# Finer pieces for the first weight load and the last output, a broadcast warm-up operand, and a reordered, unrolled second phase in a raw-Bass two-layer LoRA FFN kernel

A Trainium2 kernel in raw Bass, reviewed for correctness before it was run.

## The reference

~~~python
import numpy as np
import jax
import jax.numpy as jnp
def _softmax(x, axis=-1):
    return jax.nn.softmax(x, axis=axis)
def _gelu(x):
    return jax.nn.gelu(x, approximate=True)
def _silu(x):
    return jax.nn.silu(x)
def _sigmoid(x):
    return jax.nn.sigmoid(x)
def _layernorm(x, axis=-1, eps=1e-05):
    m = jnp.mean(x, axis=axis, keepdims=True)
    v = jnp.var(x, axis=axis, keepdims=True)
    return (x - m) / jnp.sqrt(v + eps)
def _scatter_add(tgt, idx, src, axis=0):
    return tgt.at[idx].add(src)
def _segment_sum(src, seg, n):
    return jax.ops.segment_sum(src, seg, n)
kernel_name = 'mk_adaln_ffn_d1_seqx_r8_a8d7c8'
def setup_inputs(seed: int=0):
    np.random.seed(seed)
    _w = jnp.asarray
    def _rec_inputs():
        import jax
        import jax.numpy as jnp
        _rk = jax.random.key(seed)
        x = -0.000125 + 0.9999 * jax.random.normal(jax.random.fold_in(_rk, 1), (8, 128, 512), jnp.float32)
        _lenS = 128 - jax.random.randint(jax.random.fold_in(_rk, 7), (8,), 0, max(1, 128 // 4) + 1, jnp.int32)
        _lenS2 = 128 - jax.random.randint(jax.random.fold_in(_rk, 8), (8,), 0, max(1, 128 // 4) + 1, jnp.int32)
        itok_B_0_7 = jax.random.randint(jax.random.fold_in(_rk, 11), (8,), 0, 8, jnp.int32)
        return (x, itok_B_0_7)
    x, itok_B_0_7 = _rec_inputs()
    def _L0_cond_setup():
        import jax, jax.numpy as jnp
        import numpy as np
        TOP_K = 2
        LANG_BIAS = 5.0
        SCALING = 32.0 / 16.0
        LANGUAGE_PAD_ID = -1
        key = jax.random.key(seed)
        ks = jax.random.split(key, 6)
        B, T, D, O, E, R = (4, 256, 512, 512, 8, 16)
        x = jax.random.normal(ks[0], (B, T, D), dtype=jnp.float32)
        language_ids = jax.random.randint(ks[1], (B,), 0, E).astype(jnp.int64)
        W = jax.random.normal(ks[2], (O, D), dtype=jnp.float32) * (1.0 / np.sqrt(D))
        Wr = jax.random.normal(ks[3], (E, D), dtype=jnp.float32) * (1.0 / np.sqrt(D))
        A = jax.random.normal(ks[4], (E, R, D), dtype=jnp.float32) * (1.0 / np.sqrt(D))
        Bm = jax.random.normal(ks[5], (O, R), dtype=jnp.float32) * 0.0
        Bm = jnp.broadcast_to(Bm, (E, O, R)) + jax.random.normal(ks[5], (E, O, R), dtype=jnp.float32) * 0.02
        return {'x': x, 'language_ids': language_ids, 'W': W, 'Wr': Wr, 'A': A, 'B': Bm}
    _L0_cond_all = _L0_cond_setup()
    _L0_cond_in = {k: v for k, v in _L0_cond_all.items() if k in ('W', 'Wr', 'A', 'B')}
    del _L0_cond_all
    def _L0_ffn_setup():
        import jax, jax.numpy as jnp
        import numpy as np
        NUM_EXPERTS = 8
        TOP_K = 2
        RANK = 16
        LORA_ALPHA = 32
        SCALING = LORA_ALPHA / RANK
        key = jax.random.key(seed)
        ks = jax.random.split(key, 6)
        B, S, D_IN, D_OUT = (4, 256, 512, 512)
        x = jax.random.normal(ks[0], (B, S, D_IN), dtype=jnp.float32)
        W_base = jax.random.normal(ks[1], (D_OUT, D_IN), dtype=jnp.float32) * 0.02
        b_base = jax.random.normal(ks[2], (D_OUT,), dtype=jnp.float32) * 0.02
        W_router = jax.random.normal(ks[3], (NUM_EXPERTS, D_IN), dtype=jnp.float32) * 0.02
        A = jax.random.normal(ks[4], (NUM_EXPERTS, RANK, D_IN), dtype=jnp.float32) * 0.02
        Bm = jax.random.normal(ks[5], (D_OUT, RANK), dtype=jnp.float32) * 0.02
        Bm = jnp.broadcast_to(Bm, (NUM_EXPERTS, D_OUT, RANK)) * jnp.arange(1, NUM_EXPERTS + 1, dtype=jnp.float32)[:, None, None] * 0.2
        return {'x': x, 'W_base': W_base, 'b_base': b_base, 'W_router': W_router, 'A': A, 'B': Bm}
    _L0_ffn_all = _L0_ffn_setup()
    _L0_ffn_in = {k: v for k, v in _L0_ffn_all.items() if k in ('W_base', 'b_base', 'W_router', 'A', 'B')}
    del _L0_ffn_all
    return {'x': x, 'itok_B_0_7': itok_B_0_7, 'L0_cond_W': _L0_cond_in['W'], 'L0_cond_Wr': _L0_cond_in['Wr'], 'L0_cond_A': _L0_cond_in['A'], 'L0_cond_B': _L0_cond_in['B'], 'L0_ffn_W_base': _L0_ffn_in['W_base'], 'L0_ffn_b_base': _L0_ffn_in['b_base'], 'L0_ffn_W_router': _L0_ffn_in['W_router'], 'L0_ffn_A': _L0_ffn_in['A'], 'L0_ffn_B': _L0_ffn_in['B']}
def reference(x, itok_B_0_7, L0_cond_W, L0_cond_Wr, L0_cond_A, L0_cond_B, L0_ffn_W_base, L0_ffn_b_base, L0_ffn_W_router, L0_ffn_A, L0_ffn_B):
    import jax
    import jax.numpy as jnp
    def _L0_cond_ref(x, language_ids, W, Wr, A, B):
        import jax, jax.numpy as jnp
        import numpy as np
        TOP_K = 2
        LANG_BIAS = 5.0
        SCALING = 32.0 / 16.0
        LANGUAGE_PAD_ID = -1
        base = jnp.einsum('btd,od->bto', x, W)
        E = Wr.shape[0]
        logits = jnp.einsum('btd,ed->bte', x.astype(jnp.float32), Wr.astype(jnp.float32))
        expert_targets = language_ids
        valid = expert_targets >= 0
        tgt = jnp.where(valid, expert_targets, 0)
        bias = jax.nn.one_hot(tgt, E, dtype=logits.dtype) * LANG_BIAS
        bias = jnp.where(valid[:, None], bias, 0.0)
        logits = logits + bias[:, None, :]
        topw, topi = jax.lax.top_k(logits, TOP_K)
        weights = jax.nn.softmax(topw, axis=-1)
        gates = jnp.sum(jax.nn.one_hot(topi, E, dtype=weights.dtype) * weights[..., None], axis=-2)
        gates = gates.astype(x.dtype)
        h = jnp.einsum('btd,erd->bter', x, A)
        lora_out = jnp.einsum('bter,bte,eor->bto', h, gates, B)
        return base + SCALING * lora_out
    def _L0_ffn_ref(x, W_base, b_base, W_router, A, B):
        import jax, jax.numpy as jnp
        import numpy as np
        NUM_EXPERTS = 8
        TOP_K = 2
        RANK = 16
        LORA_ALPHA = 32
        SCALING = LORA_ALPHA / RANK
        bs, seq, d_in = x.shape
        T = bs * seq
        xf = x.reshape(T, d_in)
        base = xf @ W_base.T + b_base
        logits = xf @ W_router.T
        rw, sel = jax.lax.top_k(logits, TOP_K)
        rw = jax.nn.softmax(rw, axis=-1)
        onehot = jax.nn.one_hot(sel, NUM_EXPERTS, dtype=rw.dtype)
        w = jnp.einsum('tk,tke->te', rw, onehot)
        h = jnp.einsum('td,erd->ter', xf, A)
        lora = jnp.einsum('ter,te,eor->to', h, w, B) * SCALING
        return (base + lora).reshape(bs, seq, -1)
    x = x + _L0_ffn_ref(_L0_cond_ref(x, itok_B_0_7, L0_cond_W, L0_cond_Wr, L0_cond_A, L0_cond_B), L0_ffn_W_base, L0_ffn_b_base, L0_ffn_W_router, L0_ffn_A, L0_ffn_B)
    return x
_drawn_inputs = setup_inputs
def setup_inputs(seed=0):
    import zlib
    import numpy as np
    out = dict(_drawn_inputs(seed))
    spreads = {}
    factors = {'L0_cond_Wr': 7.535, 'L0_ffn_b_base': 3.134}
    for name, (base, spread) in spreads.items():
        noise = np.random.default_rng([zlib.crc32(name.encode()), seed]).standard_normal(out[name].shape)
        drawn = base * np.exp(spread * noise) if base else spread * noise
        out[name] = jnp.asarray(drawn.astype(out[name].dtype))
    for name, factor in factors.items():
        out[name] = (out[name] * factor).astype(out[name].dtype)
    return out
~~~

## The kernel before

This version passed the check below.

~~~python
import concourse.bass as bass
from concourse import mybir
from contextlib import ExitStack
P = 128
D = 512
KC = D // P
E = 8
R = 16
ER = E * R
NB = 8
TOKENS = NB * P
HALVES = 2
HT = TOKENS // HALVES
TILES = HT // P
SM = ER + E
CW = 2 * SM + D
M2W = SM + D
RA = M2W // 2
RB = M2W - RA
S1W = D + ER
NS = S1W // P
LANG_BIAS = 5.0
WARMUPS = 9
def adaln_ffn(nc: bass.Bass, s1_d, xt_d, m1_d, m2b_d, b2_d, bias_d, ids_d, out_d):
    f32, f32r = mybir.dt.float32, mybir.dt.float32r
    i32, u32 = mybir.dt.int32, mybir.dt.uint32
    ALU = mybir.AluOpType
    ACT = mybir.ActivationFunctionType
    with ExitStack() as ctx:
        def sb(name, shape, dt):
            return ctx.enter_context(nc.sbuf_tensor(name, shape, dt))
        def sem(name):
            return ctx.enter_context(nc.semaphore(name))
        s1 = sb("s1", [P, KC, S1W + RA], f32)
        m2b = sb("m2b", [P, KC, RB], f32)
        m1 = sb("m1", [P, KC, SM], f32)
        b2 = sb("b2", [P, D], f32)
        xt = sb("xt", [P, HALVES, KC, HT], f32)
        bias = sb("bias", [P, KC], f32)
        ids = sb("ids", [P, NB], i32)
        s1_h, s1_l = sb("s1_h", [P, KC, S1W + RA], f32r), sb("s1_l", [P, KC, S1W + RA], f32r)
        m2b_h, m2b_l = sb("m2b_h", [P, KC, RB], f32r), sb("m2b_l", [P, KC, RB], f32r)
        b2_h, b2_l = sb("b2_h", [P, D], f32r), sb("b2_l", [P, D], f32r)
        xt_h, xt_l = sb("xt_h", [P, HALVES, KC, HT], f32r), sb("xt_l", [P, HALVES, KC, HT], f32r)
        cw_h, cw_l = sb("cw_h", [P, NS, CW], f32r), sb("cw_l", [P, NS, CW], f32r)
        gt_h, gt_l = sb("gt_h", [P, 2, HALVES, HT], f32r), sb("gt_l", [P, 2, HALVES, HT], f32r)
        ident = sb("ident", [P, P], f32)
        warm = sb("warm", [P, HT], f32r)
        iota_i = sb("iota_i", [P, E], i32)
        iota = sb("iota", [P, E], f32)
        lang = sb("lang", [P, NB, E], f32)
        logit = sb("logit", [P, TILES, E], f32)
        top = sb("top", [P, TILES, E], f32)
        place = sb("place", [P, TILES, E], u32)
        diff = sb("diff", [P, TILES], f32)
        expd = sb("expd", [P, TILES], f32)
        den = sb("den", [P, TILES], f32)
        pair = sb("pair", [P, TILES, 2], f32)
        hot = sb("hot", [P, TILES, 2, E], f32)
        hotw = sb("hotw", [P, TILES, 2, E], f32)
        gate = sb("gate", [P, TILES, E], f32)
        gated = sb("gated", [P, TILES, ER], f32)
        result = sb("result", [P, KC, HALVES, HT], f32)
        ps = ctx.enter_context(nc.psum_tensor("ps", [P, 8, 512], f32))
        BANK_B = (5, 6, 7, 0, 1)
        BANK_SMALL = 2
        BANK_Z = (6, 7, 0, 1)
        BANK_T = (BANK_Z[3], BANK_SMALL)
        small = ps[:, BANK_SMALL:BANK_SMALL + TILES, :]
        in_s1 = [sem(f"in_s1_{k}") for k in range(KC)]
        in_m2b, in_m1, in_b2 = sem("in_m2b"), sem("in_m1"), sem("in_b2")
        in_bias, in_ids = sem("in_bias"), sem("in_ids")
        in_x = [sem(f"in_x_{h}") for h in range(HALVES)]
        warm_set = sem("warm_set")
        ident_set = sem("ident_set")
        iota_set = sem("iota_set")
        s1_hi, s1_lo = sem("s1_hi"), sem("s1_lo")
        m2b_hi, m2b_lo = sem("m2b_hi"), sem("m2b_lo")
        m1_hi, m1_lo = sem("m1_hi"), sem("m1_lo")
        b2_hi, b2_lo = sem("b2_hi"), sem("b2_lo")
        x_hi, x_lo = sem("x_hi"), sem("x_lo")
        a_done, b_done = sem("a_done"), sem("b_done")
        a_hi, a_lo = sem("a_hi"), sem("a_lo")
        b_hi, b_lo = sem("b_hi"), sem("b_lo")
        small1_done = sem("small1_done")
        small2_done = sem("small2_done")
        exp_in, exp_out = sem("exp_in"), sem("exp_out")
        gated_done = sem("gated_done")
        t_done = sem("t_done")
        t_hi, t_lo = sem("t_hi"), sem("t_lo")
        z_done = sem("z_done")
        z_out = sem("z_out")
        stored = sem("stored")
        dve_step = sem("dve_step")
        block = ctx.enter_context(nc.Block())
        @block.sync
        def _(sp):
            for k in range(KC):
                sp.dma_start(s1[:, k, :], s1_d[k]).then_inc(in_s1[k], 16)
            sp.dma_start(m2b[:], m2b_d).then_inc(in_m2b, 16)
            sp.dma_start(m1[:], m1_d).then_inc(in_m1, 16)
            for h in range(HALVES):
                sp.dma_start(xt[:, h], xt_d[h]).then_inc(in_x[h], 16)
                if h == 0:
                    sp.dma_start(ids[:], ids_d).then_inc(in_ids, 16)
            sp.dma_start(b2[:], b2_d).then_inc(in_b2, 16)
            sp.dma_start(bias[:], bias_d).then_inc(in_bias, 16)
            for n in range(HALVES * KC):
                h, j = n // KC, n % KC
                sp.wait_ge(z_out, n + 1)
                sp.dma_start(out_d[h, j], result[:, j, h, :]).then_inc(stored, 16)
            sp.wait_ge(stored, 16 * HALVES * KC)
        @block.gpsimd
        def _(pool):
            nc.gpsimd.memset(ident[:], 0.0).then_inc(ident_set, 1)
            nc.gpsimd.iota(iota_i[:], [[1, E]], base=0, channel_multiplier=0).then_inc(iota_set, 1)
            pool.wait_ge(ident_set, 1)
            nc.gpsimd.affine_select(out=ident[:], in_=ident[:], compare_op=ALU.not_equal, fill=1.0, base=0,
                                    pattern=[[-1, P]], channel_multiplier=1).then_inc(ident_set, 1)
        @block.scalar
        def _(act):
            def hi_x(h, k):
                if k == 0:
                    act.wait_ge(in_x[h], 16)
                nc.scalar.copy(xt_h[:, h, k, :], xt[:, h, k, :]).then_inc(x_hi, 1)
            def hi_round_b(d):
                act.wait_ge(b_done, d + 1)
                nc.scalar.copy(cw_h[:, d, SM + RA:], ps[:, BANK_B[d], 0:RB]).then_inc(b_hi, 1)
            def exponential(n):
                act.wait_ge(exp_in, n + 1)
                nc.scalar.activation(expd[:], diff[:], ACT.Exp).then_inc(exp_out, 1)
            def hi_gated(n, h, layer):
                act.wait_ge(t_done, n + 1)
                nc.scalar.copy(gt_h[:, layer, h, :], ps[:, BANK_T[layer], :]).then_inc(t_hi, 1)
            for k in range(KC):
                act.wait_ge(in_s1[k], 16)
                nc.scalar.copy(s1_h[:, k, :], s1[:, k, :]).then_inc(s1_hi, 1)
            act.wait_ge(in_m2b, 16)
            nc.scalar.copy(m2b_h[:], m2b[:]).then_inc(m2b_hi, 1)
            for d in range(NS):
                act.wait_ge(a_done, d + 1)
                nc.scalar.copy(cw_h[:, d, SM:SM + RA], ps[:, d, 0:RA]).then_inc(a_hi, 1)
            act.wait_ge(in_m1, 16)
            nc.scalar.copy(cw_h[:, 0:KC, 0:SM], m1[:]).then_inc(m1_hi, 1)
            for k in range(KC):
                hi_x(0, k)
                hi_round_b(k)
            hi_round_b(KC)
            for k in range(KC):
                hi_x(1, k)
            act.wait_ge(in_b2, 16)
            nc.scalar.copy(b2_h[:], b2[:]).then_inc(b2_hi, 1)
            n = 0
            for h in range(HALVES):
                for layer in range(2):
                    exponential(n)
                    hi_gated(n, h, layer)
                    n += 1
        @block.vector
        def _(dve):
            steps = [0]
            def then(instruction):
                steps[0] += 1
                instruction.then_inc(dve_step, 1)
                dve.wait_ge(dve_step, steps[0])
            def lo(out, whole, hi):
                return nc.vector.tensor_tensor(out, whole, hi.bitcast(f32), ALU.subtract)
            def lo_x(h, k):
                if k == 0:
                    dve.wait_ge(in_x[h], 16)
                dve.wait_ge(x_hi, KC * h + k + 1)
                lo(xt_l[:, h, k, :], xt[:, h, k, :], xt_h[:, h, k, :]).then_inc(x_lo, 1)
            def lo_round_b(d):
                dve.wait_ge(b_done, d + 1)
                dve.wait_ge(b_hi, d + 1)
                lo(cw_l[:, d, SM + RA:], ps[:, BANK_B[d], 0:RB], cw_h[:, d, SM + RA:]).then_inc(b_lo, 1)
            def gates(n, h, layer):
                c = SM * layer
                if layer == 0:
                    dve.wait_ge(small1_done, TILES * (h + 1))
                    then(nc.vector.scalar_tensor_tensor(logit[:], lang[:, TILES * h:TILES * (h + 1), :], LANG_BIAS,
                                                        small[:, :, c + ER:c + SM], ALU.mult, ALU.add))
                else:
                    dve.wait_ge(small2_done, TILES * (h + 1))
                    then(nc.vector.tensor_copy(logit[:], small[:, :, c + ER:c + SM]))
                for i in range(TILES):
                    last = nc.vector.max(top[:, i, :], logit[:, i, :])
                    if i < TILES - 1:
                        last.then_inc(dve_step, 1)
                        steps[0] += 1
                then(last)
                nc.vector.tensor_tensor(diff[:], top[:, :, 1], top[:, :, 0], ALU.subtract).then_inc(exp_in, 1)
                for i in range(TILES):
                    last = nc.vector.max_index(place[:, i, :], top[:, i, :], logit[:, i, :])
                    if i < TILES - 1:
                        last.then_inc(dve_step, 1)
                        steps[0] += 1
                then(last)
                then(nc.vector.tensor_tensor(
                    hot[:], iota[:].unsqueeze(1).unsqueeze(1).to_broadcast([P, TILES, 2, E]),
                    place[:, :, 0:2].unsqueeze(3).to_broadcast([P, TILES, 2, E]), ALU.is_equal))
                dve.wait_ge(exp_out, n + 1)
                then(nc.vector.tensor_scalar(den[:], expd[:], 0.5, 0.5, ALU.mult, ALU.add))
                then(nc.vector.reciprocal(pair[:, :, 0], den[:]))
                then(nc.vector.tensor_tensor(pair[:, :, 1], pair[:, :, 0], expd[:], ALU.mult))
                then(nc.vector.tensor_tensor(hotw[:], hot[:], pair[:].unsqueeze(3).to_broadcast([P, TILES, 2, E]),
                                             ALU.mult))
                then(nc.vector.tensor_tensor(gate[:], hotw[:, :, 0, :], hotw[:, :, 1, :], ALU.add))
                if n:
                    dve.wait_ge(t_done, n)
                nc.vector.tensor_tensor(
                    gated[:].rearrange("p t (e r) -> p t e r", e=E),
                    small[:, :, c:c + ER].rearrange("p t (e r) -> p t e r", e=E),
                    gate[:].unsqueeze(3).to_broadcast([P, TILES, E, R]), ALU.mult).then_inc(gated_done, 1)
            def lo_gated(n, h, layer):
                dve.wait_ge(t_done, n + 1)
                dve.wait_ge(t_hi, n + 1)
                lo(gt_l[:, layer, h, :], ps[:, BANK_T[layer], :], gt_h[:, layer, h, :]).then_inc(t_lo, 1)
            def finish(h, j):
                dve.wait_ge(z_done, KC * h + j + 1)
                nc.vector.scalar_tensor_tensor(result[:, j, h, :], ps[:, BANK_Z[j], :], bias[:, j:j + 1],
                                               xt[:, h, j, :], ALU.add, ALU.add).then_inc(z_out, 1)
            nc.vector.memset(warm[:].bitcast(f32), 0.0).then_inc(warm_set, 1)
            for k in range(KC):
                dve.wait_ge(in_s1[k], 16)
                dve.wait_ge(s1_hi, k + 1)
                lo(s1_l[:, k, :], s1[:, k, :], s1_h[:, k, :]).then_inc(s1_lo, 1)
            dve.wait_ge(in_m2b, 16)
            dve.wait_ge(m2b_hi, 1)
            lo(m2b_l[:], m2b[:], m2b_h[:]).then_inc(m2b_lo, 1)
            for d in range(NS):
                dve.wait_ge(a_done, d + 1)
                dve.wait_ge(a_hi, d + 1)
                lo(cw_l[:, d, SM:SM + RA], ps[:, d, 0:RA], cw_h[:, d, SM:SM + RA]).then_inc(a_lo, 1)
            dve.wait_ge(in_m1, 16)
            dve.wait_ge(m1_hi, 1)
            lo(cw_l[:, 0:KC, 0:SM], m1[:], cw_h[:, 0:KC, 0:SM]).then_inc(m1_lo, 1)
            for k in range(KC):
                lo_x(0, k)
                lo_round_b(k)
            lo_round_b(KC)
            dve.wait_ge(iota_set, 1)
            then(nc.vector.tensor_copy(iota[:], iota_i[:]))
            dve.wait_ge(in_ids, 16)
            then(nc.vector.tensor_tensor(lang[:], ids[:].unsqueeze(2).to_broadcast([P, NB, E]),
                                         iota[:].unsqueeze(1).to_broadcast([P, NB, E]), ALU.is_equal))
            for k in range(KC):
                lo_x(1, k)
            dve.wait_ge(in_b2, 16)
            dve.wait_ge(b2_hi, 1)
            lo(b2_l[:], b2[:], b2_h[:]).then_inc(b2_lo, 1)
            gates(0, 0, 0)
            lo_gated(0, 0, 0)
            gates(1, 0, 1)
            lo_gated(1, 0, 1)
            dve.wait_ge(in_bias, 16)
            finish(0, 0)
            gates(2, 1, 0)
            for j in range(1, KC):
                finish(0, j)
            lo_gated(2, 1, 0)
            gates(3, 1, 1)
            lo_gated(3, 1, 1)
            for j in range(KC):
                finish(1, j)
        @block.tensor
        def _(pe):
            def product(out, lhs, rhs, start, stop, again=False):
                nc.tensor.matmul(out, lhs[0], rhs[0], start=start, stop=False, skip_group_check=again)
                nc.tensor.matmul(out, lhs[0], rhs[1], start=False, stop=False, skip_group_check=again)
                return nc.tensor.matmul(out, lhs[1], rhs[0], start=False, stop=stop, skip_group_check=again)
            def weight(k, d):
                return [t[:, k, d * P:(d + 1) * P] for t in (s1_h, s1_l)]
            def m2a(k):
                return [t[:, k, S1W:] for t in (s1_h, s1_l)]
            def small_sums(h, i):
                for k in range(KC):
                    if h == 0 and i == 0 or h == 1 and i == 1:
                        pe.wait_ge(x_lo, KC * h + k + 1)
                    last = product(ps[:, BANK_SMALL + i, 0:2 * SM],
                                   [t[:, h, k, i * P:(i + 1) * P] for t in (xt_h, xt_l)],
                                   [t[:, k, 0:2 * SM] for t in (cw_h, cw_l)], k == 0, k == KC - 1)
                last.then_inc(small1_done, 1)
            def z_part(h, j):
                for k in range(KC):
                    product(ps[:, BANK_Z[j], :],
                            [t[:, k, 2 * SM + j * P:2 * SM + (j + 1) * P] for t in (cw_h, cw_l)],
                            [t[:, h, k, :] for t in (xt_h, xt_l)], k == 0, False)
            def z_lora1(h, j):
                product(ps[:, BANK_Z[j], :],
                        [t[:, KC, 2 * SM + j * P:2 * SM + (j + 1) * P] for t in (cw_h, cw_l)],
                        [t[:, 0, h, :] for t in (gt_h, gt_l)], False, False)
            def z_lora2(h, j):
                product(ps[:, BANK_Z[j], :], [t[:, j * P:(j + 1) * P] for t in (b2_h, b2_l)],
                        [t[:, 1, h, :] for t in (gt_h, gt_l)], False, True).then_inc(z_done, 1)
            def transposes(n, layer):
                pe.wait_ge(gated_done, n + 1)
                for i in range(TILES):
                    last = nc.tensor.transpose(ps[:, BANK_T[layer], i * P:(i + 1) * P], gated[:, i, :], ident[:])
                last.then_inc(t_done, 1)
            def small_lora(n, h):
                pe.wait_ge(t_lo, n + 1)
                for i in range(TILES):
                    product(ps[:, BANK_SMALL + i, SM:2 * SM], [t[:, 0, h, i * P:(i + 1) * P] for t in (gt_h, gt_l)],
                            [t[:, KC, SM:2 * SM] for t in (cw_h, cw_l)], False, True, again=True).then_inc(small2_done, 1)
            pe.wait_ge(warm_set, 1)
            for _ in range(WARMUPS):
                nc.tensor.matmul(ps[:, BANK_B[2], :], warm[:, 0:P], warm[:], start=True, stop=True)
            for k in range(KC):
                pe.wait_ge(s1_hi, k + 1)
                if k < KC - 1:
                    for d in range(NS):
                        nc.tensor.matmul(ps[:, d, 0:RA], weight(k, d)[0], m2a(k)[0], start=k == 0, stop=False)
                    pe.wait_ge(s1_lo, k + 1)
                    for d in range(NS):
                        nc.tensor.matmul(ps[:, d, 0:RA], weight(k, d)[0], m2a(k)[1], start=False, stop=False)
                        nc.tensor.matmul(ps[:, d, 0:RA], weight(k, d)[1], m2a(k)[0], start=False, stop=False)
                else:
                    pe.wait_ge(s1_lo, k + 1)
                    for d in range(NS):
                        product(ps[:, d, 0:RA], weight(k, d), m2a(k), False, True).then_inc(a_done, 1)
            pe.wait_ge(m2b_lo, 1)
            for d in range(NS):
                if BANK_B[d] < NS:
                    pe.wait_ge(a_lo, BANK_B[d] + 1)
                for k in range(KC):
                    last = product(ps[:, BANK_B[d], 0:RB], weight(k, d), [t[:, k, :] for t in (m2b_h, m2b_l)],
                                   k == 0, k == KC - 1)
                last.then_inc(b_done, 1)
            pe.wait_ge(a_lo, NS)
            pe.wait_ge(m1_lo, 1)
            for i in range(TILES):
                if i == TILES - 1:
                    pe.wait_ge(b_lo, 1)
                small_sums(0, i)
            for h in range(HALVES):
                n = 2 * h
                if h == 0:
                    pe.wait_ge(b_lo, NS)
                for j in (0, 1):
                    if h == 1:
                        pe.wait_ge(z_out, j + 1)
                    z_part(h, j)
                if h == 0:
                    pe.wait_ge(ident_set, 2)
                else:
                    pe.wait_ge(z_out, KC)
                transposes(n, 0)
                z_part(h, 2)
                small_lora(n, h)
                z_part(h, 3)
                z_lora1(h, 0)
                z_lora1(h, 1)
                transposes(n + 1, 1)
                z_lora1(h, 2)
                z_lora1(h, 3)
                if h == 0:
                    for i in (1, 2, 3):
                        small_sums(1, i)
                    pe.wait_ge(t_lo, 2)
                    small_sums(1, 0)
                    pe.wait_ge(b2_lo, 1)
                pe.wait_ge(t_lo, n + 2)
                for j in range(KC):
                    z_lora2(h, j)
def kernel(x, itok_B_0_7, L0_cond_W, L0_cond_Wr, L0_cond_A, L0_cond_B, L0_ffn_W_base, L0_ffn_b_base, L0_ffn_W_router,
           L0_ffn_A, L0_ffn_B):
    import numpy as np
    import concourse.bacc as bacc
    from concourse.bass_utils import run_bass_kernel_spmd
    def chunks(a):
        return a.reshape(KC, P, a.shape[1]).transpose(1, 0, 2)
    f = np.asarray
    x, w1, w2 = f(x), f(L0_cond_W), f(L0_ffn_W_base)
    b1t = f(L0_cond_B).transpose(1, 0, 2).reshape(D, ER)
    a1t = f(L0_cond_A).reshape(ER, D).T
    a2t = f(L0_ffn_A).reshape(ER, D).T
    m2t = np.concatenate([a2t, f(L0_ffn_W_router).T, w2.T], axis=1)
    arrays = {
        "s1": np.concatenate([w1, b1t, m2t[:, :RA]], axis=1).reshape(KC, P, S1W + RA),
        "xt": x.reshape(HALVES, HT, KC, P).transpose(0, 3, 2, 1),
        "m1": chunks(np.concatenate([a1t, f(L0_cond_Wr).T], axis=1)),
        "m2b": chunks(m2t[:, RA:]),
        "b2": f(L0_ffn_B).transpose(0, 2, 1).reshape(ER, D),
        "bias": f(L0_ffn_b_base).reshape(KC, P).T,
        "ids": np.broadcast_to(f(itok_B_0_7), (P, NB)),
    }
    arrays = {f"in_{n}": np.ascontiguousarray(a) for n, a in arrays.items()}
    nc = bacc.Bacc("TRN2", target_bir_lowering=False, num_devices=1)
    args = [nc.dram_tensor(n, a.shape, mybir.dt.from_np(a.dtype), kind="ExternalInput").ap()
            for n, a in arrays.items()]
    out = nc.dram_tensor("out", (HALVES, KC, P, HT), mybir.dt.float32, kind="ExternalOutput").ap()
    adaln_ffn(nc, *args, out)
    r = run_bass_kernel_spmd(nc, [arrays], core_ids=[0])
    return f(r.results[0]["out"]).transpose(0, 3, 1, 2).reshape(NB, P, D)
~~~

## The change

The change shortens the head and tail of the kernel. The first `s1` chunk arrives in two DMAs, with the `m2a` columns moved to the front, so that PE can begin on the first two weight blocks early. The warm-up matmuls read a two-column tile through a broadcast instead of a 512-column one, so their memset is short and there can be more of them. The last output block is split into two 256-column pieces in separate PSUM banks, so that finishing and storing one overlaps the other, and the per-half loop is unrolled with some Z and LoRA steps moved.

~~~diff
--- before.py
+++ after.py
@@ -18,10 +18,20 @@
 RA = M2W // 2
 RB = M2W - RA
 S1W = D + ER
 NS = S1W // P
+S1_PIECES = [[(0, RA + 2 * P), (RA + 2 * P, RA + S1W)]] + [[(0, RA + S1W)]] * (KC - 1)
+S1_READY = [sum(len(p) for p in S1_PIECES[:k + 1]) for k in range(KC)]
+Q = HT // 2
+BANK_B = (5, 6, 7, 0, 1)
+BANK_SMALL = 2
+BANK_Z = (6, 7, 0, 1)
+BANK_T = (BANK_Z[3], BANK_SMALL)
+BANK_LAST = BANK_SMALL + 2
+Z_PIECES = [(h, j, BANK_Z[j], 0, HT) for h in range(HALVES) for j in range(KC)]
+Z_PIECES[-1:] = [(HALVES - 1, KC - 1, BANK_Z[KC - 1], 0, Q), (HALVES - 1, KC - 1, BANK_LAST, Q, HT)]
 LANG_BIAS = 5.0
-WARMUPS = 9
+WARMUPS = 13
 def adaln_ffn(nc: bass.Bass, s1_d, xt_d, m1_d, m2b_d, b2_d, bias_d, ids_d, out_d):
     f32, f32r = mybir.dt.float32, mybir.dt.float32r
     i32, u32 = mybir.dt.int32, mybir.dt.uint32
     ALU = mybir.AluOpType
@@ -44,9 +54,9 @@
         xt_h, xt_l = sb("xt_h", [P, HALVES, KC, HT], f32r), sb("xt_l", [P, HALVES, KC, HT], f32r)
         cw_h, cw_l = sb("cw_h", [P, NS, CW], f32r), sb("cw_l", [P, NS, CW], f32r)
         gt_h, gt_l = sb("gt_h", [P, 2, HALVES, HT], f32r), sb("gt_l", [P, 2, HALVES, HT], f32r)
         ident = sb("ident", [P, P], f32)
-        warm = sb("warm", [P, HT], f32r)
+        warm = sb("warm", [P, 2], f32r)
         iota_i = sb("iota_i", [P, E], i32)
         iota = sb("iota", [P, E], f32)
         lang = sb("lang", [P, NB, E], f32)
         logit = sb("logit", [P, TILES, E], f32)
@@ -61,14 +71,10 @@
         gate = sb("gate", [P, TILES, E], f32)
         gated = sb("gated", [P, TILES, ER], f32)
         result = sb("result", [P, KC, HALVES, HT], f32)
         ps = ctx.enter_context(nc.psum_tensor("ps", [P, 8, 512], f32))
-        BANK_B = (5, 6, 7, 0, 1)
-        BANK_SMALL = 2
-        BANK_Z = (6, 7, 0, 1)
-        BANK_T = (BANK_Z[3], BANK_SMALL)
         small = ps[:, BANK_SMALL:BANK_SMALL + TILES, :]
-        in_s1 = [sem(f"in_s1_{k}") for k in range(KC)]
+        in_s1 = [[sem(f"in_s1_{k}_{i}") for i in range(len(S1_PIECES[k]))] for k in range(KC)]
         in_m2b, in_m1, in_b2 = sem("in_m2b"), sem("in_m1"), sem("in_b2")
         in_bias, in_ids = sem("in_bias"), sem("in_ids")
         in_x = [sem(f"in_x_{h}") for h in range(HALVES)]
         warm_set = sem("warm_set")
@@ -95,22 +101,22 @@
         block = ctx.enter_context(nc.Block())
         @block.sync
         def _(sp):
             for k in range(KC):
-                sp.dma_start(s1[:, k, :], s1_d[k]).then_inc(in_s1[k], 16)
+                for i, (a, b) in enumerate(S1_PIECES[k]):
+                    sp.dma_start(s1[:, k, a:b], s1_d[k, :, a:b]).then_inc(in_s1[k][i], 16)
             sp.dma_start(m2b[:], m2b_d).then_inc(in_m2b, 16)
             sp.dma_start(m1[:], m1_d).then_inc(in_m1, 16)
             for h in range(HALVES):
                 sp.dma_start(xt[:, h], xt_d[h]).then_inc(in_x[h], 16)
                 if h == 0:
                     sp.dma_start(ids[:], ids_d).then_inc(in_ids, 16)
             sp.dma_start(b2[:], b2_d).then_inc(in_b2, 16)
             sp.dma_start(bias[:], bias_d).then_inc(in_bias, 16)
-            for n in range(HALVES * KC):
-                h, j = n // KC, n % KC
+            for n, (h, j, _, a, b) in enumerate(Z_PIECES):
                 sp.wait_ge(z_out, n + 1)
-                sp.dma_start(out_d[h, j], result[:, j, h, :]).then_inc(stored, 16)
-            sp.wait_ge(stored, 16 * HALVES * KC)
+                sp.dma_start(out_d[h, j, :, a:b], result[:, j, h, a:b]).then_inc(stored, 16)
+            sp.wait_ge(stored, 16 * len(Z_PIECES))
         @block.gpsimd
         def _(pool):
             nc.gpsimd.memset(ident[:], 0.0).then_inc(ident_set, 1)
             nc.gpsimd.iota(iota_i[:], [[1, E]], base=0, channel_multiplier=0).then_inc(iota_set, 1)
@@ -132,10 +138,11 @@
             def hi_gated(n, h, layer):
                 act.wait_ge(t_done, n + 1)
                 nc.scalar.copy(gt_h[:, layer, h, :], ps[:, BANK_T[layer], :]).then_inc(t_hi, 1)
             for k in range(KC):
-                act.wait_ge(in_s1[k], 16)
-                nc.scalar.copy(s1_h[:, k, :], s1[:, k, :]).then_inc(s1_hi, 1)
+                for i, (a, b) in enumerate(S1_PIECES[k]):
+                    act.wait_ge(in_s1[k][i], 16)
+                    nc.scalar.copy(s1_h[:, k, a:b], s1[:, k, a:b]).then_inc(s1_hi, 1)
             act.wait_ge(in_m2b, 16)
             nc.scalar.copy(m2b_h[:], m2b[:]).then_inc(m2b_hi, 1)
             for d in range(NS):
                 act.wait_ge(a_done, d + 1)
@@ -215,17 +222,19 @@
             def lo_gated(n, h, layer):
                 dve.wait_ge(t_done, n + 1)
                 dve.wait_ge(t_hi, n + 1)
                 lo(gt_l[:, layer, h, :], ps[:, BANK_T[layer], :], gt_h[:, layer, h, :]).then_inc(t_lo, 1)
-            def finish(h, j):
-                dve.wait_ge(z_done, KC * h + j + 1)
-                nc.vector.scalar_tensor_tensor(result[:, j, h, :], ps[:, BANK_Z[j], :], bias[:, j:j + 1],
-                                               xt[:, h, j, :], ALU.add, ALU.add).then_inc(z_out, 1)
+            def finish(n):
+                h, j, bank, a, b = Z_PIECES[n]
+                dve.wait_ge(z_done, n + 1)
+                nc.vector.scalar_tensor_tensor(result[:, j, h, a:b], ps[:, bank, a:b], bias[:, j:j + 1],
+                                               xt[:, h, j, a:b], ALU.add, ALU.add).then_inc(z_out, 1)
             nc.vector.memset(warm[:].bitcast(f32), 0.0).then_inc(warm_set, 1)
             for k in range(KC):
-                dve.wait_ge(in_s1[k], 16)
-                dve.wait_ge(s1_hi, k + 1)
-                lo(s1_l[:, k, :], s1[:, k, :], s1_h[:, k, :]).then_inc(s1_lo, 1)
+                for i, (a, b) in enumerate(S1_PIECES[k]):
+                    dve.wait_ge(in_s1[k][i], 16)
+                    dve.wait_ge(s1_hi, S1_READY[k] - len(S1_PIECES[k]) + i + 1)
+                    lo(s1_l[:, k, a:b], s1[:, k, a:b], s1_h[:, k, a:b]).then_inc(s1_lo, 1)
             dve.wait_ge(in_m2b, 16)
             dve.wait_ge(m2b_hi, 1)
             lo(m2b_l[:], m2b[:], m2b_h[:]).then_inc(m2b_lo, 1)
             for d in range(NS):
@@ -253,47 +262,50 @@
             lo_gated(0, 0, 0)
             gates(1, 0, 1)
             lo_gated(1, 0, 1)
             dve.wait_ge(in_bias, 16)
-            finish(0, 0)
+            finish(0)
+            finish(1)
             gates(2, 1, 0)
-            for j in range(1, KC):
-                finish(0, j)
+            for j in range(2, KC):
+                finish(j)
             lo_gated(2, 1, 0)
             gates(3, 1, 1)
             lo_gated(3, 1, 1)
-            for j in range(KC):
-                finish(1, j)
+            for n in range(KC, len(Z_PIECES)):
+                finish(n)
         @block.tensor
         def _(pe):
             def product(out, lhs, rhs, start, stop, again=False):
                 nc.tensor.matmul(out, lhs[0], rhs[0], start=start, stop=False, skip_group_check=again)
                 nc.tensor.matmul(out, lhs[0], rhs[1], start=False, stop=False, skip_group_check=again)
                 return nc.tensor.matmul(out, lhs[1], rhs[0], start=False, stop=stop, skip_group_check=again)
             def weight(k, d):
-                return [t[:, k, d * P:(d + 1) * P] for t in (s1_h, s1_l)]
+                return [t[:, k, RA + d * P:RA + (d + 1) * P] for t in (s1_h, s1_l)]
             def m2a(k):
-                return [t[:, k, S1W:] for t in (s1_h, s1_l)]
+                return [t[:, k, 0:RA] for t in (s1_h, s1_l)]
             def small_sums(h, i):
                 for k in range(KC):
                     if h == 0 and i == 0 or h == 1 and i == 1:
                         pe.wait_ge(x_lo, KC * h + k + 1)
                     last = product(ps[:, BANK_SMALL + i, 0:2 * SM],
                                    [t[:, h, k, i * P:(i + 1) * P] for t in (xt_h, xt_l)],
                                    [t[:, k, 0:2 * SM] for t in (cw_h, cw_l)], k == 0, k == KC - 1)
                 last.then_inc(small1_done, 1)
-            def z_part(h, j):
+            def z_part(n):
+                h, j, bank, a, b = Z_PIECES[n]
                 for k in range(KC):
-                    product(ps[:, BANK_Z[j], :],
+                    product(ps[:, bank, a:b],
                             [t[:, k, 2 * SM + j * P:2 * SM + (j + 1) * P] for t in (cw_h, cw_l)],
-                            [t[:, h, k, :] for t in (xt_h, xt_l)], k == 0, False)
-            def z_lora1(h, j):
-                product(ps[:, BANK_Z[j], :],
-                        [t[:, KC, 2 * SM + j * P:2 * SM + (j + 1) * P] for t in (cw_h, cw_l)],
-                        [t[:, 0, h, :] for t in (gt_h, gt_l)], False, False)
-            def z_lora2(h, j):
-                product(ps[:, BANK_Z[j], :], [t[:, j * P:(j + 1) * P] for t in (b2_h, b2_l)],
-                        [t[:, 1, h, :] for t in (gt_h, gt_l)], False, True).then_inc(z_done, 1)
+                            [t[:, h, k, a:b] for t in (xt_h, xt_l)], k == 0, False)
+            def z_lora1(n):
+                h, j, bank, a, b = Z_PIECES[n]
+                product(ps[:, bank, a:b], [t[:, KC, 2 * SM + j * P:2 * SM + (j + 1) * P] for t in (cw_h, cw_l)],
+                        [t[:, 0, h, a:b] for t in (gt_h, gt_l)], False, False)
+            def z_lora2(n):
+                h, j, bank, a, b = Z_PIECES[n]
+                product(ps[:, bank, a:b], [t[:, j * P:(j + 1) * P] for t in (b2_h, b2_l)],
+                        [t[:, 1, h, a:b] for t in (gt_h, gt_l)], False, True).then_inc(z_done, 1)
             def transposes(n, layer):
                 pe.wait_ge(gated_done, n + 1)
                 for i in range(TILES):
                     last = nc.tensor.transpose(ps[:, BANK_T[layer], i * P:(i + 1) * P], gated[:, i, :], ident[:])
@@ -304,22 +316,27 @@
                     product(ps[:, BANK_SMALL + i, SM:2 * SM], [t[:, 0, h, i * P:(i + 1) * P] for t in (gt_h, gt_l)],
                             [t[:, KC, SM:2 * SM] for t in (cw_h, cw_l)], False, True, again=True).then_inc(small2_done, 1)
             pe.wait_ge(warm_set, 1)
             for _ in range(WARMUPS):
-                nc.tensor.matmul(ps[:, BANK_B[2], :], warm[:, 0:P], warm[:], start=True, stop=True)
-            for k in range(KC):
-                pe.wait_ge(s1_hi, k + 1)
-                if k < KC - 1:
-                    for d in range(NS):
-                        nc.tensor.matmul(ps[:, d, 0:RA], weight(k, d)[0], m2a(k)[0], start=k == 0, stop=False)
-                    pe.wait_ge(s1_lo, k + 1)
-                    for d in range(NS):
-                        nc.tensor.matmul(ps[:, d, 0:RA], weight(k, d)[0], m2a(k)[1], start=False, stop=False)
-                        nc.tensor.matmul(ps[:, d, 0:RA], weight(k, d)[1], m2a(k)[0], start=False, stop=False)
-                else:
-                    pe.wait_ge(s1_lo, k + 1)
-                    for d in range(NS):
-                        product(ps[:, d, 0:RA], weight(k, d), m2a(k), False, True).then_inc(a_done, 1)
+                nc.tensor.matmul(ps[:, BANK_B[2], :], warm[:, 0:1].to_broadcast([P, P]), warm[:, 0:1].to_broadcast([P, 512]),
+                                 start=True, stop=True)
+            for k in range(KC - 1):
+                for d in range(NS):
+                    if k == 0 and RA + d * P >= S1_PIECES[0][0][1]:
+                        pe.wait_ge(s1_hi, 2)
+                    else:
+                        pe.wait_ge(s1_hi, S1_READY[k] - (k == 0))
+                    nc.tensor.matmul(ps[:, d, 0:RA], weight(k, d)[0], m2a(k)[0], start=k == 0, stop=False)
+                for d in range(NS):
+                    if k == 0 and RA + d * P < S1_PIECES[0][0][1]:
+                        pe.wait_ge(s1_lo, 1)
+                    else:
+                        pe.wait_ge(s1_lo, S1_READY[k])
+                    nc.tensor.matmul(ps[:, d, 0:RA], weight(k, d)[0], m2a(k)[1], start=False, stop=False)
+                    nc.tensor.matmul(ps[:, d, 0:RA], weight(k, d)[1], m2a(k)[0], start=False, stop=False)
+            pe.wait_ge(s1_lo, S1_READY[KC - 1])
+            for d in range(NS):
+                product(ps[:, d, 0:RA], weight(KC - 1, d), m2a(KC - 1), False, True).then_inc(a_done, 1)
             pe.wait_ge(m2b_lo, 1)
             for d in range(NS):
                 if BANK_B[d] < NS:
                     pe.wait_ge(a_lo, BANK_B[d] + 1)
@@ -332,38 +349,43 @@
             for i in range(TILES):
                 if i == TILES - 1:
                     pe.wait_ge(b_lo, 1)
                 small_sums(0, i)
-            for h in range(HALVES):
-                n = 2 * h
-                if h == 0:
-                    pe.wait_ge(b_lo, NS)
-                for j in (0, 1):
-                    if h == 1:
-                        pe.wait_ge(z_out, j + 1)
-                    z_part(h, j)
-                if h == 0:
-                    pe.wait_ge(ident_set, 2)
-                else:
-                    pe.wait_ge(z_out, KC)
-                transposes(n, 0)
-                z_part(h, 2)
-                small_lora(n, h)
-                z_part(h, 3)
-                z_lora1(h, 0)
-                z_lora1(h, 1)
-                transposes(n + 1, 1)
-                z_lora1(h, 2)
-                z_lora1(h, 3)
-                if h == 0:
-                    for i in (1, 2, 3):
-                        small_sums(1, i)
-                    pe.wait_ge(t_lo, 2)
-                    small_sums(1, 0)
-                    pe.wait_ge(b2_lo, 1)
-                pe.wait_ge(t_lo, n + 2)
-                for j in range(KC):
-                    z_lora2(h, j)
+            pe.wait_ge(b_lo, NS)
+            z_part(0)
+            z_part(1)
+            pe.wait_ge(ident_set, 2)
+            transposes(0, 0)
+            z_part(2)
+            small_lora(0, 0)
+            z_part(3)
+            for n in range(KC):
+                z_lora1(n)
+            transposes(1, 1)
+            for i in (1, 2, 3):
+                small_sums(1, i)
+            pe.wait_ge(t_lo, 2)
+            small_sums(1, 0)
+            pe.wait_ge(b2_lo, 1)
+            for n in range(KC):
+                z_lora2(n)
+            for n in (KC, KC + 1):
+                pe.wait_ge(z_out, n - KC + 1)
+                z_part(n)
+            pe.wait_ge(z_out, KC)
+            transposes(2, 0)
+            z_part(KC + 2)
+            small_lora(2, 1)
+            z_part(KC + 3)
+            for n in range(KC, KC + 3):
+                z_lora1(n)
+            transposes(3, 1)
+            z_part(KC + 4)
+            z_lora1(KC + 3)
+            z_lora1(KC + 4)
+            pe.wait_ge(t_lo, 4)
+            for n in range(KC, len(Z_PIECES)):
+                z_lora2(n)
 def kernel(x, itok_B_0_7, L0_cond_W, L0_cond_Wr, L0_cond_A, L0_cond_B, L0_ffn_W_base, L0_ffn_b_base, L0_ffn_W_router,
            L0_ffn_A, L0_ffn_B):
     import numpy as np
     import concourse.bacc as bacc
@@ -376,9 +398,9 @@
     a1t = f(L0_cond_A).reshape(ER, D).T
     a2t = f(L0_ffn_A).reshape(ER, D).T
     m2t = np.concatenate([a2t, f(L0_ffn_W_router).T, w2.T], axis=1)
     arrays = {
-        "s1": np.concatenate([w1, b1t, m2t[:, :RA]], axis=1).reshape(KC, P, S1W + RA),
+        "s1": np.concatenate([m2t[:, :RA], w1, b1t], axis=1).reshape(KC, P, S1W + RA),
         "xt": x.reshape(HALVES, HT, KC, P).transpose(0, 3, 2, 1),
         "m1": chunks(np.concatenate([a1t, f(L0_cond_Wr).T], axis=1)),
         "m2b": chunks(m2t[:, RA:]),
         "b2": f(L0_ffn_B).transpose(0, 2, 1).reshape(ER, D),
~~~

## The check

The check is the build for the chip, then a run in the instruction-level simulator with its race detector on. The run must end, and the outputs must be finite and agree with the reference within bounds. The ways it can end:

A. it passes
B. a data race: two accesses to the same memory (SBUF, PSUM or DRAM) that nothing orders, a PSUM bank conflict among them
C. a semaphore race: a wait that different increments can meet, or an increment or clear that is not ordered with a wait and can change what the wait sees
D. deadlock or hang: instructions wait on each other for ever, whether the build finds the cycle, the simulator stops, or the run times out
E. NaN or inf turns up in an output or on the way
F. wrong values: finite, but they differ from the reference by more than the check allows
G. a read of memory that was never written or still holds another tile's data, or an access out of bounds
H. the build refuses the kernel: no space, an operand or instruction that the hardware rules do not allow, or a check of the builder such as low-precision accumulation
I. the chip stops the program with an error

## The review, before the run

The constants are RA = 324, S1W = 640, NS = 5 and SM = 136. `S1_PIECES[0]` is (0, 580) and (580, 964), the other chunks are whole, and `S1_READY` = [2, 3, 4, 5]. `Z_PIECES` has nine entries: 0 to 6 whole, 7 = bank 1 columns 0:256, 8 = bank 4 columns 256:512.

**First stage.**
- ACT increments `s1_hi` five times in order.
- DVE waits for `S1_READY[k] - len(S1_PIECES[k]) + i + 1`, which is 1, 2, 3, 4, 5, and increments `s1_lo` five times. Each DMA has its own semaphore.
- For k = 0, `weight(0, d)` covers 324+128d to 452+128d. Blocks 0 and 1 end at 580, inside piece 0, as does `m2a` (0:324), so a wait of 1 is enough.
- Block 2 starts at exactly 580, and `>=` sends it to the wait of 2. The low-part waits are 1, 1, 2, 2, 2, then 3, 4 and 5.
- The last chunk drops its `s1_hi` wait. `s1_lo` 5 follows DVE's wait on `s1_hi` 5, and the passing version already relied on the same chain for `m2b_lo` and `m1_lo`.
- The host concatenation `[m2t[:, :RA], w1, b1t]` matches both new slices. Stage B reads weights through the same helper.

**PSUM, first half.**
- `z_part(0)` to `z_part(3)` use banks 6, 7, 0 and 1. Bank 1 first holds transposes; `small_lora(0, 0)` waits for `t_lo` 1 before `z_part(3)` overwrites it.
- All `z_lora1` calls now precede `transposes(1, 1)`. They need only the layer-0 `gt` data, which `t_lo` 1 covers.
- That transpose waits for `gated_done` 2, so DVE has finished with banks 2 to 5. `small_sums(1, 1..3)` rely on the same fact.
- `small_sums(1, 0)` waits for `t_lo` 2 before reusing bank 2. `z_lora2` relies on that wait and on `b2_lo`.

**PSUM, second half.**
- Pieces 4 and 5 reuse banks 6 and 7 after `z_out` 1 and 2, which are `finish(0)` and `finish(1)`.
- `z_out` 4 comes before the transposes in bank 1 and `z_part(6)` in bank 0.
- `z_part(7)` follows the `t_lo` 3 wait in `small_lora(2, 1)`, so bank 1 has been evacuated.
- Bank 4 is the small bank of token tile 2. `z_part(8)` follows `transposes(3, 1)`, which waits for `gated_done` 4. That increment sits on the last DVE read of `small`, and ACT does not read that bank after its `a_hi` copies.
- The group in bank 4 has stopped, and `start=k == 0` clears the bank's written-bits before columns 256:512 are overwritten. Only those columns are read.
- While `finish(7)` reads bank 1, PE can be writing only bank 4.

**Progress.**
- `finish(1)` before `gates(2, 1, 0)` needs `z_done` 2. PE issues all four `z_lora2` calls before it blocks on `z_out` 1.
- `gates(2, ...)` needs `small1_done` 8, reached before those calls. `finish(2)` and `finish(3)` precede `lo_gated(2, 1, 0)`, so PE's `z_out` 4 wait is met before DVE needs `t_done` 3.
- `small2_done` reaches 8 and `t_lo` reaches 4. `z_done` and `z_out` reach 9. SP stores nine pieces and waits for 144.

**Buffers and numerics.** `gt` slots are distinct per layer and half. `gated` is rewritten only after `t_done`. Pieces of `result` are disjoint and stored after their own `z_out`. The three-product split is unchanged; only column ranges differ.

**Least trusted place.** The warm-up operands are `warm[:, 0:1].to_broadcast([P, P])` and `.to_broadcast([P, 512])`: step-0 float32r stationary and moving operands. Both columns are memset, and PE waits for `warm_set`. The 512 outputs fill bank 7 exactly, and stage B restarts that bank on the same engine. The address is element-aligned, and partitions come from dim 0 with a normal row step. No rule in view forbids step 0 in the free dimension, though an operand check specific to float32r remains possible.

Chances: A 83%, B 4%, C 1%, D 2%, E 1%, F 2%, G 1%, H 5%, I 1%.

Forecast: A.

## The result

The version passed the check.

## An earlier try

An earlier version of this change failed with a data race:

~~~text
PsumBankConflict: PSUM bank conflict (core 0): DVE READ(ps) and the earlier Activation READ(ps) both use PSUM bank 1, partitions 0-31, and nothing orders them: the earlier instruction is Activation instruction #29 and engine DVE is only synchronized with Activation instructions through #28. Two engines may not access one 2048-byte PSUM bank within the same 32-partition quadrant at the same time, reads included and whether or not their bytes overlap (here partitions 0-127 on Activation and 0-127 on DVE): the bank is one single-ported RAM per partition and the hardware does not arbitrate. On trn2 the NEFF runs to completion and NRT reports TRAINIUM_NC_ERROR_TYPE_PSUM_COLLISION (NRT_EXEC_COMPLETED_WITH_ERR, code 1004), a colliding read can return corrupted data and a colliding Activation or DVE write is mostly dropped; measured for every pairing of a PE write, an Activation read or write and a DVE read or write in one block, clean across quadrants and across banks. Order the two with a semaphore wait, or put them on different banks. (neuron-cc's scheduler fences such pairs, in a pass concourse does not run; Tile serializes the accesses to each PSUM bank.)
[cut]
~~~

From that version to this one:

~~~diff
--- before.py
+++ after.py
@@ -22,8 +22,13 @@
 S1_PIECES = [[(0, RA + 2 * P), (RA + 2 * P, RA + S1W)]] + [[(0, RA + S1W)]] * (KC - 1)
 S1_READY = [sum(len(p) for p in S1_PIECES[:k + 1]) for k in range(KC)]
 Q = HT // 2
-Z_PIECES = [(h, j, 0, HT) for h in range(HALVES) for j in range(KC)]
-Z_PIECES[-1:] = [(HALVES - 1, KC - 1, 0, Q), (HALVES - 1, KC - 1, Q, HT)]
+BANK_B = (5, 6, 7, 0, 1)
+BANK_SMALL = 2
+BANK_Z = (6, 7, 0, 1)
+BANK_T = (BANK_Z[3], BANK_SMALL)
+BANK_LAST = BANK_SMALL + 2
+Z_PIECES = [(h, j, BANK_Z[j], 0, HT) for h in range(HALVES) for j in range(KC)]
+Z_PIECES[-1:] = [(HALVES - 1, KC - 1, BANK_Z[KC - 1], 0, Q), (HALVES - 1, KC - 1, BANK_LAST, Q, HT)]
 LANG_BIAS = 5.0
 WARMUPS = 13
 def adaln_ffn(nc: bass.Bass, s1_d, xt_d, m1_d, m2b_d, b2_d, bias_d, ids_d, out_d):
@@ -67,10 +72,6 @@
         gated = sb("gated", [P, TILES, ER], f32)
         result = sb("result", [P, KC, HALVES, HT], f32)
         ps = ctx.enter_context(nc.psum_tensor("ps", [P, 8, 512], f32))
-        BANK_B = (5, 6, 7, 0, 1)
-        BANK_SMALL = 2
-        BANK_Z = (6, 7, 0, 1)
-        BANK_T = (BANK_Z[3], BANK_SMALL)
         small = ps[:, BANK_SMALL:BANK_SMALL + TILES, :]
         in_s1 = [[sem(f"in_s1_{k}_{i}") for i in range(len(S1_PIECES[k]))] for k in range(KC)]
         in_m2b, in_m1, in_b2 = sem("in_m2b"), sem("in_m1"), sem("in_b2")
@@ -111,7 +112,7 @@
                     sp.dma_start(ids[:], ids_d).then_inc(in_ids, 16)
             sp.dma_start(b2[:], b2_d).then_inc(in_b2, 16)
             sp.dma_start(bias[:], bias_d).then_inc(in_bias, 16)
-            for n, (h, j, a, b) in enumerate(Z_PIECES):
+            for n, (h, j, _, a, b) in enumerate(Z_PIECES):
                 sp.wait_ge(z_out, n + 1)
                 sp.dma_start(out_d[h, j, :, a:b], result[:, j, h, a:b]).then_inc(stored, 16)
             sp.wait_ge(stored, 16 * len(Z_PIECES))
@@ -136,8 +137,7 @@
                 nc.scalar.activation(expd[:], diff[:], ACT.Exp).then_inc(exp_out, 1)
             def hi_gated(n, h, layer):
                 act.wait_ge(t_done, n + 1)
-                for q in range(0, HT, Q):
-                    nc.scalar.copy(gt_h[:, layer, h, q:q + Q], ps[:, BANK_T[layer], q:q + Q]).then_inc(t_hi, 1)
+                nc.scalar.copy(gt_h[:, layer, h, :], ps[:, BANK_T[layer], :]).then_inc(t_hi, 1)
             for k in range(KC):
                 for i, (a, b) in enumerate(S1_PIECES[k]):
                     act.wait_ge(in_s1[k][i], 16)
@@ -221,14 +221,12 @@
                     gate[:].unsqueeze(3).to_broadcast([P, TILES, E, R]), ALU.mult).then_inc(gated_done, 1)
             def lo_gated(n, h, layer):
                 dve.wait_ge(t_done, n + 1)
-                for i, q in enumerate(range(0, HT, Q)):
-                    dve.wait_ge(t_hi, 2 * n + i + 1)
-                    lo(gt_l[:, layer, h, q:q + Q], ps[:, BANK_T[layer], q:q + Q],
-                       gt_h[:, layer, h, q:q + Q]).then_inc(t_lo, 1)
+                dve.wait_ge(t_hi, n + 1)
+                lo(gt_l[:, layer, h, :], ps[:, BANK_T[layer], :], gt_h[:, layer, h, :]).then_inc(t_lo, 1)
             def finish(n):
-                h, j, a, b = Z_PIECES[n]
+                h, j, bank, a, b = Z_PIECES[n]
                 dve.wait_ge(z_done, n + 1)
-                nc.vector.scalar_tensor_tensor(result[:, j, h, a:b], ps[:, BANK_Z[j], a:b], bias[:, j:j + 1],
+                nc.vector.scalar_tensor_tensor(result[:, j, h, a:b], ps[:, bank, a:b], bias[:, j:j + 1],
                                                xt[:, h, j, a:b], ALU.add, ALU.add).then_inc(z_out, 1)
             nc.vector.memset(warm[:].bitcast(f32), 0.0).then_inc(warm_set, 1)
             for k in range(KC):
@@ -293,27 +291,27 @@
                                    [t[:, h, k, i * P:(i + 1) * P] for t in (xt_h, xt_l)],
                                    [t[:, k, 0:2 * SM] for t in (cw_h, cw_l)], k == 0, k == KC - 1)
                 last.then_inc(small1_done, 1)
-            def z_part(h, j):
+            def z_part(n):
+                h, j, bank, a, b = Z_PIECES[n]
                 for k in range(KC):
-                    product(ps[:, BANK_Z[j], :],
+                    product(ps[:, bank, a:b],
                             [t[:, k, 2 * SM + j * P:2 * SM + (j + 1) * P] for t in (cw_h, cw_l)],
-                            [t[:, h, k, :] for t in (xt_h, xt_l)], k == 0, False)
-            def z_lora1(h, j):
-                product(ps[:, BANK_Z[j], :],
-                        [t[:, KC, 2 * SM + j * P:2 * SM + (j + 1) * P] for t in (cw_h, cw_l)],
-                        [t[:, 0, h, :] for t in (gt_h, gt_l)], False, False)
-            def z_lora2(h):
-                for hh, j, a, b in Z_PIECES:
-                    if hh == h:
-                        product(ps[:, BANK_Z[j], a:b], [t[:, j * P:(j + 1) * P] for t in (b2_h, b2_l)],
-                                [t[:, 1, h, a:b] for t in (gt_h, gt_l)], False, True).then_inc(z_done, 1)
+                            [t[:, h, k, a:b] for t in (xt_h, xt_l)], k == 0, False)
+            def z_lora1(n):
+                h, j, bank, a, b = Z_PIECES[n]
+                product(ps[:, bank, a:b], [t[:, KC, 2 * SM + j * P:2 * SM + (j + 1) * P] for t in (cw_h, cw_l)],
+                        [t[:, 0, h, a:b] for t in (gt_h, gt_l)], False, False)
+            def z_lora2(n):
+                h, j, bank, a, b = Z_PIECES[n]
+                product(ps[:, bank, a:b], [t[:, j * P:(j + 1) * P] for t in (b2_h, b2_l)],
+                        [t[:, 1, h, a:b] for t in (gt_h, gt_l)], False, True).then_inc(z_done, 1)
             def transposes(n, layer):
                 pe.wait_ge(gated_done, n + 1)
                 for i in range(TILES):
                     last = nc.tensor.transpose(ps[:, BANK_T[layer], i * P:(i + 1) * P], gated[:, i, :], ident[:])
                 last.then_inc(t_done, 1)
             def small_lora(n, h):
-                pe.wait_ge(t_lo, 2 * n + 2)
+                pe.wait_ge(t_lo, n + 1)
                 for i in range(TILES):
                     product(ps[:, BANK_SMALL + i, SM:2 * SM], [t[:, 0, h, i * P:(i + 1) * P] for t in (gt_h, gt_l)],
                             [t[:, KC, SM:2 * SM] for t in (cw_h, cw_l)], False, True, again=True).then_inc(small2_done, 1)
@@ -352,35 +350,41 @@
                 if i == TILES - 1:
                     pe.wait_ge(b_lo, 1)
                 small_sums(0, i)
-            for h in range(HALVES):
-                n = 2 * h
-                if h == 0:
-                    pe.wait_ge(b_lo, NS)
-                for j in (0, 1):
-                    if h == 1:
-                        pe.wait_ge(z_out, j + 1)
-                    z_part(h, j)
-                if h == 0:
-                    pe.wait_ge(ident_set, 2)
-                else:
-                    pe.wait_ge(z_out, KC)
-                transposes(n, 0)
-                z_part(h, 2)
-                small_lora(n, h)
-                z_part(h, 3)
-                z_lora1(h, 0)
-                transposes(n + 1, 1)
-                z_lora1(h, 1)
-                z_lora1(h, 2)
-                z_lora1(h, 3)
-                if h == 0:
-                    for i in (1, 2, 3):
-                        small_sums(1, i)
-                    pe.wait_ge(t_lo, 4)
-                    small_sums(1, 0)
-                    pe.wait_ge(b2_lo, 1)
-                pe.wait_ge(t_lo, 2 * n + 4)
-                z_lora2(h)
+            pe.wait_ge(b_lo, NS)
+            z_part(0)
+            z_part(1)
+            pe.wait_ge(ident_set, 2)
+            transposes(0, 0)
+            z_part(2)
+            small_lora(0, 0)
+            z_part(3)
+            for n in range(KC):
+                z_lora1(n)
+            transposes(1, 1)
+            for i in (1, 2, 3):
+                small_sums(1, i)
+            pe.wait_ge(t_lo, 2)
+            small_sums(1, 0)
+            pe.wait_ge(b2_lo, 1)
+            for n in range(KC):
+                z_lora2(n)
+            for n in (KC, KC + 1):
+                pe.wait_ge(z_out, n - KC + 1)
+                z_part(n)
+            pe.wait_ge(z_out, KC)
+            transposes(2, 0)
+            z_part(KC + 2)
+            small_lora(2, 1)
+            z_part(KC + 3)
+            for n in range(KC, KC + 3):
+                z_lora1(n)
+            transposes(3, 1)
+            z_part(KC + 4)
+            z_lora1(KC + 3)
+            z_lora1(KC + 4)
+            pe.wait_ge(t_lo, 4)
+            for n in range(KC, len(Z_PIECES)):
+                z_lora2(n)
 def kernel(x, itok_B_0_7, L0_cond_W, L0_cond_Wr, L0_cond_A, L0_cond_B, L0_ffn_W_base, L0_ffn_b_base, L0_ffn_W_router,
            L0_ffn_A, L0_ffn_B):
     import numpy as np
~~~

## Which parts matter

Each of these was run through the same check:

- the change without its part at lines 308 to 380 (from `nc.tensor.matmul(ps[:, BANK_B[2], :], warm[:, 0:P], warm[:], start=Tru`) of the kernel before: was refused by the build ("IndexError: slice (Some(0), Some(128), None) for dimension 1 is out of range [0, 2] for [128, 2] /   line 405, in kernel: adaln_ffn(nc, *args, out) /   line 276, in adaln_ffn: @block.tensor")

## Why

The run passed, so the simulator's race detector raised nothing against this version's orderings described below.

**Banks 1 and 2, read by both ACT and DVE.** The earlier try failed here. It copied each transpose in two halves of one bank, and DVE went ahead after `dve.wait_ge(t_hi, 2 * n + i + 1)`. After the first half was counted, DVE read bank 1 while ACT could still be copying the second half of it.

The message fits. Counting ACT's copies and activations from 1, five `s1` copies, one `m2b`, five `a`, one `m1`, nine mixed `x` and `b`, four `x` and one `b2` make 26. The exponential is #27, and the two half copies are #28 and #29. DVE was synchronized "through #28" and collided with #29.

The passing version has one copy per `transposes` call and `dve.wait_ge(t_hi, n + 1)`, so ACT has finished with the bank before DVE's subtraction reads it.

**Bank 1 and the split last output.** In the earlier try both halves of the last block stayed in `BANK_Z[j]`. Its first `z_done` would have let DVE read bank 1 while PE wrote the second half there. That is the same kind of conflict; the message shown names only the ACT and DVE pair, so this second one is not run on its own. The passing version gives the second half `BANK_LAST`, which is bank 4, so `finish(7)` reads bank 1 while PE writes bank 4.

**Bank 4 used again.** The small sums fill columns 0:272 of it (2 × 136), and piece 8 uses 256:512. The two overlap in columns 256:272, and the second layer's logits of token tile 2 sit in 264:272. `z_part(KC + 4)` comes after `transposes(3, 1)`, whose `pe.wait_ge(gated_done, n + 1)` waits for 4, set by DVE's last read of `small`. Moving that call ahead of the transposes would leave PE's write unordered with DVE's reads of bank 4, and could spoil those logits (not run).

**Banks 6, 7, 0 and 1 in the second half.** Pieces 4 and 5 wait for `z_out` 1 and 2. `pe.wait_ge(z_out, KC)` stands before the transposes in bank 1 and piece 6 in bank 0. Piece 7 follows the `t_lo` 3 wait inside `small_lora(2, 1)`.

**First load.** Weight blocks 0 and 1 end at column 324 + 256 = 580, exactly the end of the first piece. Block 2 starts at 580, and `>=` sends it to `pe.wait_ge(s1_hi, 2)`. With `>`, block 2 would start after the first piece alone and read columns not yet rounded (not run).

**Warm-up operands.** The build and simulator took the step-0 f32r operands. The run without the part at lines 308 to 380 (PE's sequence and the host's packing of `s1`) was refused because `warm[:, 0:P]` asks for 128 columns of a `[P, 2]` tile. It shows that the two-column tile cannot keep the old operand, and says nothing of the waits in that part.

The evidence does not settle which of the remaining edits a pass needs, nor whether any of them saves time.

## On a chip

The PSUM page of the Trainium skill measures two engines on one bank and quadrant at once as a hardware error with wrong data, reads against reads included, so the ordering that the simulator checked is one a chip needs too. Nothing shown runs this kernel on a chip: neither the step-0 f32r operands nor the value of 13 warm-up matmuls on zeros is confirmed there.

## The review in hindsight

The forecast was right. The decisive step was to follow each PSUM bank through the unrolled second half and close it with a semaphore. The two places that mattered most were bank 4, "`z_part(8)` follows `transposes(3, 1)`, which waits for `gated_done` 4", and the tail, "While `finish(7)` reads bank 1, PE can be writing only bank 4."

One gap is real. Bank 1 is called "evacuated" on the strength of `t_lo`, but the review never states what orders ACT's copy against DVE's subtraction inside that bank. The line is `dve.wait_ge(t_hi, n + 1)` after a single whole-bank copy. It is unchanged in this version, so the forecast did not suffer, yet it is the pair on which the earlier try failed.

The bank 4 argument also leaves out that columns 256:272 belong to both users, which makes that wait a matter of values as well as of bank sharing.

The place trusted least, the step-0 f32r operands, did no harm in the build or the simulator.

## What to carry to other kernels

When work on one PSUM bank is cut into pieces so that engines can overlap, check the whole bank and not the columns: two engines on one bank and quadrant need an order even when both only read disjoint columns. A piece that is meant to overlap another engine's work needs a different bank or quadrant, and in the bank chosen it needs an order after the last access of every other engine that used it before. When a load is split, work out which consumer slices start on the cut or reach past it and confirm that each waits for the later piece.
